# A change to a kernel

A Trainium2 kernel in raw Bass. Each change is traced through the code before it is run; then its result is given, and at the end why.

## The inputs

From the reference program:

~~~python
kernel_name = 'mk_adaln_d1_jaxref_r8_d071d9'
_drawn_inputs = setup_inputs
def setup_inputs(seed: int=0):
    np.random.seed(seed)
    _w = jnp.asarray
    def _L0_attn_setup():
        import jax, jax.numpy as jnp
        import numpy as np
        BLOCK_H = 32
        BLOCK_W = 32
        N_FEAT = 512
        K_FEAT = 512
        key = jax.random.key(seed)
        k1, k2, k3 = jax.random.split(key, 3)
        data = jax.random.normal(k1, (4, 128, K_FEAT), dtype=jnp.float32)
        weight = jax.random.normal(k2, (N_FEAT, K_FEAT), dtype=jnp.float32) * 0.02
        nb, kb = (N_FEAT // BLOCK_H, K_FEAT // BLOCK_W)
        block_pattern = jax.random.randint(k3, (nb, kb), 0, 2, dtype=jnp.int32)
        mask = jnp.repeat(jnp.repeat(block_pattern, BLOCK_H, axis=0), BLOCK_W, axis=1)
        return {'data': data, 'weight': weight, 'mask': mask}
    _L0_attn_in = _L0_attn_setup()
    def _L0_ffn_setup():
        import jax, jax.numpy as jnp
        import numpy as np
        HIDDEN = 512
        INTER = 1376
        SPARSITY = 0.5
        def _ternary_weight(key, out_dim, in_dim, sparsity):
            k_mask, k_sign = jax.random.split(key)
            nonzero = jax.random.bernoulli(k_mask, 1.0 - sparsity, (out_dim, in_dim))
            sign = jnp.where(jax.random.bernoulli(k_sign, 0.5, (out_dim, in_dim)), 1.0, -1.0)
            return (nonzero * sign).astype(jnp.float32)
        key = jax.random.key(seed)
        kx, kg, ku, kd, ksg, ksu, ksd = jax.random.split(key, 7)
        x = jax.random.normal(kx, (4, 256, HIDDEN), dtype=jnp.float32)
        Wg = _ternary_weight(kg, INTER, HIDDEN, SPARSITY)
        Wu = _ternary_weight(ku, INTER, HIDDEN, SPARSITY)
        Wd = _ternary_weight(kd, HIDDEN, INTER, SPARSITY)
        ag = jax.random.uniform(ksg, (INTER,), dtype=jnp.float32, minval=0.5, maxval=1.5) / np.sqrt(HIDDEN)
        au = jax.random.uniform(ksu, (INTER,), dtype=jnp.float32, minval=0.5, maxval=1.5) / np.sqrt(HIDDEN)
        ad = jax.random.uniform(ksd, (HIDDEN,), dtype=jnp.float32, minval=0.5, maxval=1.5) / np.sqrt(INTER)
        return {'x': x, 'Wg': Wg, 'Wu': Wu, 'Wd': Wd, 'ag': ag, 'au': au, 'ad': ad}
    _L0_ffn_in = _L0_ffn_setup()
    _L0_c = _w((lambda *s: np.random.randn(*s).astype(np.float32) * 0.05)(2, 512))
    _L0_wmod = _w((lambda *s: np.random.randn(*s).astype(np.float32) * 0.05)(512, 6 * 512) * 512 ** (-0.5))
    _d = {'L0_attn_data': _L0_attn_in['data'], 'L0_attn_weight': _L0_attn_in['weight'], 'L0_attn_mask': _L0_attn_in['mask'], 'L0_ffn_Wg': _L0_ffn_in['Wg'], 'L0_ffn_Wu': _L0_ffn_in['Wu'], 'L0_ffn_Wd': _L0_ffn_in['Wd'], 'L0_ffn_ag': _L0_ffn_in['ag'], 'L0_ffn_au': _L0_ffn_in['au'], 'L0_ffn_ad': _L0_ffn_in['ad'], 'L0_c': _L0_c, 'L0_wmod': _L0_wmod}
    _x0 = _d['L0_attn_data']
    _d['L0_attn_data'] = jax.random.normal(jax.random.fold_in(jax.random.key(seed), 1), (2, 512, 512), dtype=_x0.dtype)
    del _x0
    return _d
def setup_inputs(seed=0):
    import zlib
    import numpy as np
    out = dict(_drawn_inputs(seed))
    spreads = {}
    factors = {'L0_ffn_ag': 3.044, 'L0_ffn_au': 3.55, 'L0_ffn_ad': 3.581}
    for name, (base, spread) in spreads.items():
        noise = np.random.default_rng([zlib.crc32(name.encode()), seed]).standard_normal(out[name].shape)
        drawn = base * np.exp(spread * noise) if base else spread * noise
        out[name] = jnp.asarray(drawn.astype(out[name].dtype))
    for name, factor in factors.items():
        out[name] = (out[name] * factor).astype(out[name].dtype)
    return out
~~~

## The kernel

This version passes the check below. Parts that the changes do not touch are left out, as marked.

~~~python
from contextlib import ExitStack
import concourse.bass as bass
from concourse import mybir
F32 = mybir.dt.float32
F32R = mybir.dt.float32r
I32 = mybir.dt.int32
U16 = mybir.dt.uint16
U8 = mybir.dt.uint8
ALU = mybir.AluOpType
ACT = mybir.ActivationFunctionType
AX_X = mybir.AxisListType.X
AX_XY = mybir.AxisListType.XY
P = 128
D = 512
KT = D // P
NB = 2
TT = 4
SEQ = TT * P
F = 1376
C = -(-F // P)
FT = F - (C - 1) * P
BLK = 32
NBLK = D // BLK
EPS = 1e-5
GATE_MIN = 0.25
STEPS = NB * C
WARM_UP = 17
BY_POOL = TT
SETS = 4
SET_OF = [0, 1, 1, 2]
GATE_AT = 2 * KT
BLK_BANK = [7, 6, 7, 7]
MOST = 3 * KT
H1_CHUNK = C + -NB * KT * SEQ // (3 * D)
TURN_CHUNK = H1_CHUNK - 4
GRP = P // BLK
XN_FIRST = 2 * TT
MOVES = [(i, j) for i in range(P // BLK) for j in range(P // BLK) if i != j]
BY_SYNC = 7
LAG = 2
FIRST_ALONE = [0, 3]
HELD = 4
HALF = D // 2
SHIFT = BLK + NB
CHECKS_AT = {0: 1, 1: 1, 2: 1, 3: 1, 4: 1, 5: 1}
GROUPS = [(0, 4), (4, C - HELD), (C - HELD, C)]
GROUP_OF = [g for g, (a, b) in enumerate(GROUPS) for _ in range(a, b)]
def gu_bank(s, u):
    return 3 if (s, u) == (1, 1) else (2 * s + u + 2) % 3
def adaln_block(nc, x, att_w, att_mask, cond, mod_ln1, mod_ln2, mod_gate, w_gu, w_gu_tail, w_down,
                scales, scales_tail, down_scale, out):
    with ExitStack() as ctx:
        def sb(name, shape, dt=F32):
            return ctx.enter_context(nc.sbuf_tensor(name, shape, dt))
        def sem(name):
            return ctx.enter_context(nc.semaphore(name))
        xt = sb("xt", [P, NB * TT, D])
        xn = sb("xn", [P, TT, D])
        ht = sb("ht", [P, NB, KT, 2, SEQ], F32R)
        hbuf = sb("hbuf", [P, 2, SEQ])
        awork = sb("awork", [P, KT, D])
        maskt = sb("maskt", [P, KT, D], I32)
        in_split = sb("in_split", [P, 3, 2, D], F32R)
        modw = sb("modw", [P, 3, KT, D])
        rows = sb("rows", [P, 3, P])
        wffn = sb("wffn", [P, C, 3 * D])
        whi_gu = sb("whi_gu", [P, 2, 2 * D], F32R)
        whi_dn = sb("whi_dn", [P, 3, D], F32R)
        junk = sb("junk", [P, 3 * D], U8)
        scal = sb("scal", [P, C, 2])
        adc = sb("adc", [P, KT])
        gcol = sb("gcol", [P, 2, KT, NB])
        gscr = sb("gscr", [P, 2, KT, NB])
        gfin = sb("gfin", [P, 2, BLK])
        gturn = sb("gturn", [P, 2, BLK])
        gate_line = nc.dram_tensor("gate_line", (2, NB, KT, P), F32, kind="Internal").ap()
        condt = sb("condt", [P, KT, NB])
        sc = sb("sc", [P, KT, MOST * SHIFT])
        ident = sb("ident", [P, P])
        blkones = sb("blkones", [P, P])
        onerow = sb("onerow", [P, 1])
        onecol = sb("onecol", [P, 1])
        msum = sb("msum", [P, KT, NBLK])
        keep = sb("keep", [P, KT, NBLK])
        colv = sb("colv", [P, 2, KT, NB])
        modc = sb("modc", [P, 2, KT, 4])
        bns = sb("bns", [P, 2 * NB, TT, 6])
        mv = sb("mv", [P, 2 * NB, TT, 2])
        veps = sb("veps", [P, 2 * NB, TT])
        rstd = sb("rstd", [P, 2 * NB, TT])
        mhalf = sb("mhalf", [P, TT])
        chk = sb("chk", [P, C])
        flagv = sb("flagv", [P, len(GROUPS)], F32R)
        onecol_r = sb("onecol_r", [P, 2], F32R)
        flags = sb("flags", [1, len(GROUPS)], I32)
        gates = maskt[:, :, :].bitcast(F32)
        early = wffn[:, TURN_CHUNK:H1_CHUNK, :].rearrange("p c n -> p (c n)")
        xq0 = early[:, 0:TT * D].rearrange("p (j n) -> p j n", n=TT * P)
        xb0 = early[:, TT * D:2 * TT * D].rearrange("p (i n) -> p i n", n=D)
        xturn = early[:, 2 * TT * D:3 * TT * D].rearrange("p (k s) -> p k s", s=SEQ)
        xq = modw[:, 0, :, :].rearrange("p t (j k c) -> p t j k c", j=P // BLK, k=KT)
        xb = modw[:, 1, :, :].rearrange("p t (i k c) -> p t i k c", i=P // BLK, k=KT)
        h1 = wffn[:, H1_CHUNK:C, :].rearrange("p c n -> p (c n)")[:, 0:NB * KT * SEQ]\
            .rearrange("p (b k t) -> p b k t", b=NB, k=KT)
        silu_g = awork[:, 0:2, :]
        inner = awork[:, 2:4, :]
        def raw_gu(c, u, k):
            return wffn[:, c, (u * KT + k) * P:(u * KT + k + 1) * P]
        def raw_d(c):
            return wffn[:, c, 2 * D:3 * D]
        def whi_d(s):
            return ht[:, 0, 1, 0, :] if s == STEPS - 1 else whi_dn[:, s % 3, :]
        def inner_part(s, part):
            return ht[:, 0, 0, part, :] if s == STEPS - 1 else in_split[:, s % 3, part, :]
        bank = [ctx.enter_context(nc.psum_tensor(f"bank{i}", [P, D], F32)) for i in range(8)]
# ... lines 116 to 119 left out
        d_mask = [sem(f"d_mask{k}") for k in range(KT)]
        d_ln2 = [sem(f"d_ln2_{k}") for k in range(2)]
        d_gate = [sem(f"d_gate{k}") for k in range(2)]
        d_ffn = [sem(f"d_ffn{c}") for c in range(C)]
# ... lines 124 to 130 left out
        silu_c = sem("silu_c")
        rows_done = sem("rows_done")
        rows_copied = sem("rows_copied")
        cols_done = sem("cols_done")
# ... lines 135 to 168 left out
        flag_done = sem("flag_done")
        flag_ok = sem("flag_ok")
        ones_r_ok = sem("ones_r_ok")
# ... lines 172 to 175 left out
        silu_ok = sem("silu_ok")
        inner_ok = sem("inner_ok")
        in_hi = sem("in_hi")
        in_lo = sem("in_lo")
        down_mm = sem("down_mm")
        acc_mm = sem("acc_mm")
        acc_read = sem("acc_read")
        out_ok = sem("out_ok")
        out_last = sem("out_last")
        half_mm = sem("half_mm")
        half_read = sem("half_read")
        def wait_down(eng, s):
            if s % C == C - 1:
                eng.wait_ge(acc_mm, TT * (s // C + 1))
            else:
                eng.wait_ge(down_mm, s - s // C + 1)
        def move_first(eng, n):
            i, j = MOVES[n]
            eng.dma_start(xb0[BLK * j:BLK * (j + 1), i, :], xq0[BLK * i:BLK * (i + 1), j, :])\
               .then_inc(d_turn[j], 16)
        def store_gate(eng, layer):
            eng.wait_ge(gturn_ok, layer + 1)
            line = gate_line[layer].rearrange("b k i -> (b k) i")
            for g in range(GRP):
                eng.dma_start(line[:, g * BLK:(g + 1) * BLK], gturn[BLK * g:BLK * g + NB * KT, layer, :])\
                   .then_inc(d_line[layer], 16)
        block = ctx.enter_context(nc.Block())
        @block.sync
        def _(sp):
            for t in range(TT):
                sp.dma_start(xt[:, t, :], x[t * P:(t + 1) * P, :]).then_inc(d_x[t], 16)
            def load_mask(k):
                sp.dma_start(maskt[:, k, :], att_mask[k * P:(k + 1) * P, :]).then_inc(d_mask[k], 16)
            def load_ln1(k):
                sp.dma_start(modw[:, k // 2, 2 * (k % 2):2 * (k % 2) + 2, :], mod_ln1[k])\
                  .then_inc(d_ln1[k], 16)
            def load_att(k):
                sp.dma_start(awork[:, k, :], att_w[k * P:(k + 1) * P, :]).then_inc(d_att[k], 16)
            def load_x(t):
                sp.dma_start(xt[:, t, :], x[t * P:(t + 1) * P, :]).then_inc(d_x[t], 16)
            load_mask(0)
            load_ln1(0)
            load_att(0)
            load_ln1(1)
            load_ln1(2)
            load_mask(1)
            load_att(1)
            for t in range(TT, NB * TT):
                load_x(t)
            load_mask(2)
            load_att(2)
            load_ln1(3)
            sp.dma_start(modw[:, 2, :, :], mod_gate[0]).then_inc(d_gate[0], 16)
            load_mask(3)
            load_att(3)
            sp.wait_ge(rows_done, 2)
            sp.dma_start(modw[:, 0, :, :], mod_ln2[0]).then_inc(d_ln2[0], 16)
            sp.wait_ge(xn_ok, XN_FIRST + TT)
            for n in range(BY_SYNC):
                move_first(sp, n)
            sp.wait_ge(rows_done, 3)
            sp.dma_start(modw[:, 1, :, :], mod_ln2[1]).then_inc(d_ln2[1], 16)
            sp.dma_start(modw[:, 2, :, :], mod_gate[1]).then_inc(d_gate[1], 16)
            for c in range(C):
                if c == TURN_CHUNK:
                    sp.wait_ge(h_ok, 2 * TT)
                if c == H1_CHUNK:
                    sp.wait_ge(att_done, NB * TT)
                if c < C - 1:
                    sp.dma_start(wffn[:, c, 0:2 * D], w_gu[c]).then_inc(d_ffn[c], 16)
                    sp.dma_start(raw_d(c), w_down[c * P:(c + 1) * P, :]).then_inc(d_ffn[c], 16)
                else:
                    sp.wait_ge(tail_zero, 1)
                    sp.dma_start(wffn[:, c, 0:2 * D].rearrange("p (n i) -> p n i", i=P)[:, :, 0:FT],
                                 w_gu_tail).then_inc(d_ffn[c], 16)
                    sp.dma_start(wffn[0:FT, c, 2 * D:3 * D], w_down[c * P:F, :])\
                      .then_inc(d_ffn[c], 16)
            sp.wait_ge(xn_ok, XN_FIRST + 3 * TT)
            for j in range(P // BLK):
                for i in range(P // BLK):
                    sp.dma_start(modw[BLK * j:BLK * (j + 1), 1, :, i * P:(i + 1) * P],
                                 modw[BLK * i:BLK * (i + 1), 0, :, j * P:(j + 1) * P]).then_inc(d_blocks[j], 16)
            store_gate(sp, 1)
            sp.wait_ge(d_line[1], 16 * GRP)
            sp.wait_ge(msum_ok, KT)
            sp.dma_start(gates[:, NB:2 * NB, :].rearrange("p b n -> p (b n)"),
                         gate_line[1].rearrange("b k i -> (b k i)").partition_broadcast(P))\
              .then_inc(d_gates, 16)
            for n in range(BY_POOL):
                sp.wait_ge(out_ok, n + 1)
                sp.dma_start(out[n * P:(n + 1) * P, :], xt[:, n, :]).then_inc(d_out, 16)
            sp.wait_ge(d_out, 16 * (NB * TT + 1))
        @block.gpsimd
        def _(pool):
            pool.memset(ident[:, :], 0.0).then_inc(ident_z, 1)
            pool.memset(mhalf[:, :], -0.5).then_inc(ident_z, 1)
            pool.wait_ge(ident_z, 2)
            pool.affine_select(out=ident[:, :], in_=ident[:, :], compare_op=ALU.not_equal, fill=1.0,
                               base=0, pattern=[[-1, P]], channel_multiplier=1).then_inc(ident_ok, 1)
            def inverse_deviation(q, half):
                two = slice(2 * half, 2 * half + 2)
                pool.wait_ge(veps_ok, 2 * q + half + 1)
                pool.tensor_tensor(rstd[:, q, two], veps[:, q, two], mhalf[:, 0:2], ALU.pow)\
                    .then_inc(rstd_ok, 1)
            def mask_weights(k):
                pool.wait_ge(d_att[k], 16)
                pool.wait_ge(keep_ok, k + 1)
                w = awork[:, k, :].rearrange("p (b i) -> p b i", i=BLK)
                pool.tensor_tensor(w, w, keep[:, k, :].unsqueeze(2).to_broadcast([P, NBLK, BLK]),
                                   ALU.mult).then_inc(masked, 1)
            def add_to_x(b, t):
                n = b * TT + t
                pool.wait_ge(att_read, n + 1)
                pool.tensor_tensor(xt[:, n, :], xt[:, n, :], xn[:, t, :], ALU.add).then_inc(x1_ok, 1)
            inverse_deviation(0, 0)
# ... lines 291 to 310 left out
        def _(act):
# ... lines 312 to 318 left out
            act.activation(sc[:, :, :].rearrange("p j (i m) -> p j i m", m=SHIFT)[:, :, :, 0:NB],
                           condt[:, :, :].unsqueeze(2).to_broadcast([P, KT, MOST, NB]), ACT.Silu)\
               .then_inc(silu_c, 1)
            def copy_rows(n):
                act.wait_ge(rows_done, n + 1)
                if n == 0:
                    act.wait_ge(consts_ok, 6)
                if n == 3:
                    act.wait_ge(cols_done, 1)
                act.activation(rows[:, n % 3, :], bank[2 if n == 3 else 6][:, 0:P], ACT.Identity,
                               bias=onerow[:, 0:1]).then_inc(rows_copied, 1)
            def copy_gate(n, src):
                act.wait_ge(gate_done, n + 1)
                act.wait_ge(msum_ok, KT)
                act.activation(gates[:, n, :], src[:, :], ACT.Copy).then_inc(gate_ok, 1)
            def modulate(n):
                q, k = divmod(n, KT)
                layer, b = divmod(q, NB)
                act.wait_ge(xt_done, n + 1)
                act.wait_ge(modc_ok, SETS if layer else SET_OF[k] + 1)
                if q < 2:
                    dst = h1[:, b, k, :]
                else:
                    dst = hbuf[:, n % 2, :]
                    if n >= 10:
                        act.wait_ge(h_lo, n - 9)
                src = [bank[4 + n % 2][:, :], xturn[:, k, :], bank[n % 2][:, :], xn[:, k, :]][q]
                part = slice(0, SEQ)
                if n in FIRST_ALONE:
                    part = slice(P, SEQ)
                    act.activation(dst[:, 0:P], src[:, 0:P], ACT.Identity,
                                   bias=modc[:, layer, k, 2 + b:3 + b],
                                   scale=modc[:, layer, k, b:b + 1]).then_inc(h_first, 1)
                act.activation(dst[:, part], src[:, part], ACT.Identity,
                               bias=modc[:, layer, k, 2 + b:3 + b],
                               scale=modc[:, layer, k, b:b + 1]).then_inc(h_ok, 1)
            def check_chunk(c):
                act.wait_ge(d_ffn[c], 32)
                if c == C - 1:
                    act.wait_ge(tail_zero, 1)
                if c:
                    act.wait_ge(checked, c)
                low = wffn[:, c, :].bitcast(U16).rearrange("p (n h) -> p n h", h=2)[:, :, 0]
                act.activation(junk[:, :], low, ACT.Copy, accum_out=chk[:, c:c + 1])\
                   .then_inc(checked, 1)
            def round_gu(s):
                act.wait_ge(d_ffn[s % C], 32)
                if s >= 2:
                    act.wait_ge(up_mm, s - 1)
                act.activation(whi_gu[:, s % 2, :], wffn[:, s % C, 0:2 * D], ACT.Copy)\
                   .then_inc(wgu_hi, 1)
            def round_d(s):
                if s == STEPS - 1:
                    act.wait_ge(up_mm, C)
                elif s >= 3:
                    wait_down(act, s - 3)
                act.activation(whi_d(s), raw_d(s % C), ACT.Copy).then_inc(wd_hi, 1)
            check_at = iter(range(C))
            copy_rows(0)
            modulate(0)
            copy_rows(1)
            modulate(1)
            modulate(2)
            act.wait_ge(xn_ok, XN_FIRST + TT)
            move_first(act, BY_SYNC)
            move_first(act, BY_SYNC + 1)
            move_first(act, BY_SYNC + 2)
            move_first(act, BY_SYNC + 3)
            copy_rows(2)
            move_first(act, BY_SYNC + 4)
            modulate(3)
            copy_gate(0, bank[6])
            modulate(4)
            store_gate(act, 0)
            modulate(5)
            modulate(6)
            modulate(7)
            check_chunk(next(check_at))
            act.wait_ge(d_line[0], 16 * GRP)
            act.dma_start(gates[:, 1, :], gate_line[0, 1].rearrange("k i -> (k i)").partition_broadcast(P))\
               .then_inc(d_gate_first, 16)
            check_chunk(next(check_at))
            copy_rows(3)
            check_chunk(next(check_at))
            modulate(8)
            modulate(9)
            check_chunk(next(check_at))
            modulate(10)
            modulate(11)
            round_gu(0)
            check_chunk(next(check_at))
            for s in range(STEPS):
                if s + 1 < STEPS:
                    round_gu(s + 1)
                if s == 0:
                    for _ in range(CHECKS_AT[s]):
                        check_chunk(next(check_at))
                act.wait_ge(gate_mm, s + 1)
                if s == 0:
                    act.wait_ge(d_small, 48)
                if s >= 2:
                    act.wait_ge(inner_ok, s - 1)
                act.activation(silu_g[:, s % 2, :], bank[gu_bank(s, 0)][:, :], ACT.Silu,
                               scale=scal[:, s % C, 0:1]).then_inc(silu_ok, 1)
                round_d(s)
                if s > 0:
                    for _ in range(CHECKS_AT.get(s, 0)):
                        check_chunk(next(check_at))
                if 6 <= s < 10:
                    modulate(6 + s)
            for n in range(BY_POOL, NB * TT - 1):
                act.wait_ge(out_last, n - BY_POOL + 1)
                act.dma_start(out[n * P:(n + 1) * P, :], xt[:, n, :]).then_inc(d_out, 16)
            n = NB * TT - 1
            for i in range(2):
                cols = slice(i * HALF, (i + 1) * HALF)
                act.wait_ge(out_last, n - BY_POOL + 1 + i)
                act.dma_start(out[n * P:(n + 1) * P, cols], xt[:, n, cols]).then_inc(d_out, 16)
        @block.vector
        def _(dve):
            dve.memset(blkones[:, :], 0.0).then_inc(zeroed, 1)
            dve.memset(scal[:, C - 1, :], 0.0).then_inc(zeroed, 1)
            dve.memset(sc[:, :, :], 0.0).then_inc(zeroed, 1)
            dve.memset(gfin[:, :, :], 0.0).then_inc(zeroed, 1)
            dve.wait_ge(zeroed, 3)
            for g in range(P // BLK):
                s = slice(g * BLK, (g + 1) * BLK)
                dve.memset(blkones[s, s], 1.0).then_inc(consts_ok, 1)
            dve.memset(onecol[:, :], 1.0).then_inc(consts_ok, 1)
            scale_rows = ident[:, 0:2 * KT * NB].rearrange("p (k v b) -> p v b k", v=2, b=NB)[:, 0, :, :]
            dve.wait_ge(ident_ok, 1)
            dve.tensor_reduce(onerow[:, :], scale_rows, AX_XY, ALU.add).then_inc(consts_ok, 1)
            def stats(q, t):
                n = q * TT + t
                if q < 2:
                    dve.wait_ge(d_x[n], 16)
                else:
                    dve.wait_ge(x1_ok, n - NB * TT + 1)
                dve.bn_stats(bns[:, q, t, :], xt[:, n % (NB * TT), :]).then_inc(bn_done, 1)
                dve.wait_ge(bn_done, n + 1)
                dve.bn_aggr(mv[:, q, t, :], bns[:, q, t, :]).then_inc(stats_ok, 1)
                if t % 2:
                    dve.wait_ge(stats_ok, n + 1)
                    dve.tensor_scalar(veps[:, q, t - 1:t + 1], mv[:, q, t - 1:t + 1, 1], EPS, None, ALU.add)\
                       .then_inc(veps_ok, 1)
            def normalise_half(half, tiles):
                cols = slice(half * HALF, (half + 1) * HALF)
                for t in tiles:
                    if half == 0 and t % 2 == 0:
                        dve.wait_ge(rstd_ok, t // 2 + 1)
                        dve.wait_ge(stats_ok, t + 2)
                    dve.tensor_scalar(xn[:, t, cols], xt[:, t, cols], mv[:, 0, t, 0:1], rstd[:, 0, t:t + 1],
                                      ALU.subtract, ALU.mult).then_inc(xn_ok, 1)
            def normalise(q, tiles=range(TT)):
# ... lines 473 to 476 left out
                if q == 3:
                    dve.wait_ge(rows_done, SETS)
                for t in tiles:
                    if t % 2 == 0:
# ... lines 481 to 490 left out
            def keep_in_place(j):
                own = slice(BLK * j, BLK * (j + 1))
                dve.wait_ge(xn_ok, XN_FIRST + TT)
                dve.tensor_copy(xb0[own, j, :], xq0[own, j, :]).then_inc(kept_ok, 1)
            def transpose_first(k):
                if k == 0:
                    for j in range(GRP):
                        dve.wait_ge(d_turn[j], 16 * (GRP - 1))
                    dve.wait_ge(kept_ok, GRP)
                    dve.wait_ge(xt_done, TT)
                dve.transpose(xturn[:, k, :].rearrange("p (t i c) -> p i t c", t=TT, c=BLK),
                              xb0.rearrange("p i (t k c) -> p i t k c", t=TT, c=BLK)[:, :, :, k, :])\
                   .then_inc(xt_done, 1)
            def transpose_blocks(k):
                for j in range(P // BLK):
                    dve.wait_ge(d_blocks[j], 16 * (P // BLK))
                dve.wait_ge(xt_done, 3 * TT)
                dve.transpose(xn[:, k, :].rearrange("p (t i c) -> p t i c", t=TT, c=BLK), xb[:, :, :, k, :])\
                   .then_inc(xt_done, 1)
            def sum_mask(k):
                dve.wait_ge(d_mask[k], 16)
                dve.tensor_reduce(msum[:, k, :], maskt[:, k, :].rearrange("p (b i) -> p b i", i=BLK),
                                  AX_X, ALU.add).then_inc(msum_ok, 1)
            def keep_blocks(k):
                dve.wait_ge(blk_done, k + 1)
                dve.tensor_scalar(keep[:, k, :], bank[BLK_BANK[k]][:, 0:NBLK], 0.0, None, ALU.is_gt)\
                   .then_inc(keep_ok, 1)
            def sum_columns(use, src, first, count, dst):
                dve.wait_ge(cols_done, use + 1)
                part = src[:, 0:P].rearrange("p (j r) -> p r j", r=BLK)[:, first * NB:(first + count) * NB, :]
                return dve.tensor_reduce(dst, part, AX_X, ALU.add)
            def mod_columns(n):
                if n == SETS - 1:
                    dst = modc[:, 1, :, :]
                else:
                    dst = modc[:, 0, SET_OF.index(n):SET_OF.index(n) + SET_OF.count(n), :]
                sum_columns(n, bank[3 if n == SETS - 1 else 7], 0, 2 * dst.shape[1],
                            dst.rearrange("p k v -> p (k v)")).then_inc(modc_ok, 1)
            def gate_sums(layer):
                sum_columns(SETS - 2 + layer, bank[3 if layer else 7], GATE_AT, KT,
                            colv[:, layer, :, :].rearrange("p i b -> p (i b)")).then_inc(cols_ok, 1)
            def split(n):
                b, k = divmod(n - NB * KT, KT)
                i = n - NB * KT + 1
                dve.wait_ge(h_ok, n + 1)
                dve.tensor_copy(ht[:, b, k, 0, :], hbuf[:, n % 2, :]).then_inc(h_hi, 1)
                dve.wait_ge(h_hi, i)
                dve.tensor_tensor(ht[:, b, k, 1, :], hbuf[:, n % 2, :],
                                  ht[:, b, k, 0, :].bitcast(F32), ALU.subtract).then_inc(h_lo, 1)
# ... lines 540 to 562 left out
            def gate_linear(b, t):
                n = b * TT + t
                dve.wait_ge(att_done, n + 1)
                dve.wait_ge(xt_done, 3 * TT if b else TT)
                if b:
                    dve.wait_ge(d_gate_first, 16)
                    dve.wait_ge(x1_ok, TT)
                else:
                    dve.wait_ge(gate_ok, 1)
                dve.scalar_tensor_tensor(xn[:, t, :], bank[4 * b + t][:, :], 2.0, gates[:, b, :],
                                         ALU.mult, ALU.mult).then_inc(att_read, 1)
            def flag_vector(g):
                a, z = GROUPS[g]
                dve.wait_ge(checked, z)
                dve.tensor_reduce(flagv[:, g:g + 1], chk[:, a:z], AX_X, ALU.max)\
                   .then_inc(flagv_ok, 1)
            def read_flag(g):
                dve.wait_ge(flag_done, g + 1)
                dve.tensor_scalar(flags[0:1, g:g + 1], bank[3][0:1, 0:1], 0.0, None, ALU.is_gt)\
                   .then_inc(flag_ok, 1)
            def ffn_inner(s):
                c = s % C
                if s == 0:
                    dve.wait_ge(d_small, 48)
                dve.wait_ge(up_mm, s + 1)
                dve.wait_ge(silu_ok, s + 1)
                if s >= 2:
                    dve.wait_ge(in_lo, s - 1)
                dve.scalar_tensor_tensor(inner[:, s % 2, :], bank[gu_bank(s, 1)][:, :],
                                         scal[:, c, 1:2], silu_g[:, s % 2, :],
                                         ALU.mult, ALU.mult).then_inc(inner_ok, 1)
                dve.wait_ge(inner_ok, s + 1)
                if 3 <= s < STEPS - 1:
                    wait_down(dve, s - 3)
                hi, lo = inner_part(s, 0), inner_part(s, 1)
                dve.tensor_copy(hi, inner[:, s % 2, :]).then_inc(in_hi, 1)
                dve.wait_ge(in_hi, s + 1)
                dve.tensor_tensor(lo, inner[:, s % 2, :], hi.bitcast(F32), ALU.subtract)\
                   .then_inc(in_lo, 1)
            def gate_ffn(b, t):
                n = b * TT + t
                dve.wait_ge(acc_mm, n + 1)
                dve.wait_ge(d_gates, 16)
                dve.wait_ge(h_ok, 4 * TT)
                if b:
                    dve.wait_ge(out_ok, TT)
                dve.scalar_tensor_tensor(xn[:, t, :], bank[4 + t][:, :], 2.0, gates[:, 2 + b, :],
                                         ALU.mult, ALU.mult).then_inc(acc_read, 1)
            for t in range(TT):
                stats(0, t)
            sum_mask(0)
            normalise_half(0, range(TT))
            keep_blocks(0)
            mod_columns(0)
            normalise_half(1, range(TT))
            sum_mask(1)
            stats(1, 0)
            mod_columns(1)
            keep_blocks(1)
            stats(1, 1)
            stats(1, 2)
            sum_mask(2)
            stats(1, 3)
            keep_blocks(2)
            normalise(1)
            sum_mask(3)
            for j in range(GRP):
                keep_in_place(j)
            keep_blocks(3)
            mod_columns(2)
            gate_sums(0)
            guard_gate(0)
            transpose_first(0)
            for t in range(TT):
                gate_linear(0, t)
            transpose_first(1)
            transpose_first(2)
            transpose_first(3)
            for t in range(TT):
                stats(2, t)
            normalise(2)
            mod_columns(3)
            gate_sums(1)
            split(8)
            split(9)
            flag_vector(0)
            read_flag(0)
            split(10)
            split(11)
            dve.tensor_copy(onecol_r[:, :], onecol[:, 0:1].to_broadcast([P, 2])).then_inc(ones_r_ok, 1)
            for s in range(STEPS):
                if s == 0:
                    for t in range(TT):
                        gate_linear(1, t)
                for g, (first, _) in enumerate(GROUPS):
                    if s == first - 1:
                        flag_vector(g)
                        read_flag(g)
                ffn_inner(s)
                if s == 0:
                    stats(3, 0)
                    stats(3, 1)
                if s == 1:
                    stats(3, 2)
                    stats(3, 3)
                if s == 2:
                    normalise(3)
                if s == 3:
                    guard_gate(1)
                if 5 <= s < 9:
                    transpose_blocks(s - 5)
                if 6 <= s < 10:
                    split(6 + s)
                if s == C + LAG - 1:
                    for t in range(TT):
                        gate_ffn(0, t)
            for t in range(TT - 1):
                n = TT + t
                gate_ffn(1, t)
                dve.wait_ge(acc_read, n + 1)
                dve.tensor_tensor(xt[:, n, :], xt[:, n, :], xn[:, t, :], ALU.add)\
                   .then_inc(out_last, 1)
            n = NB * TT - 1
            for i, src in enumerate((bank[7], bank[3])):
                cols = slice(i * HALF, (i + 1) * HALF)
                dve.wait_ge(half_mm, i + 1)
                dve.scalar_tensor_tensor(xn[:, TT - 1, cols], src[:, cols], 2.0, gates[:, 3, cols],
                                         ALU.mult, ALU.mult).then_inc(half_read, 1)
                dve.wait_ge(half_read, i + 1)
                dve.tensor_tensor(xt[:, n, cols], xt[:, n, cols], xn[:, TT - 1, cols], ALU.add)\
                   .then_inc(out_last, 1)
        @block.tensor
        def _(pe):
            def mod_rows(blocks, dst):
                for i, (at, source) in enumerate(blocks):
                    for j in range(KT):
                        last = pe.matmul(dst[BLK * j:BLK * (j + 1), 0:P], sc[:, j, at * BLK:(at + 1) * BLK],
                                         source(j), start=(i == 0), stop=(i == len(blocks) - 1))
                last.then_inc(rows_done, 1)
            def ln1_block(k, v):
                m = modw[:, k // 2, 2 * (k % 2):2 * (k % 2) + 2, :].rearrange("p a n -> p (a n)")
                return lambda j: m[:, (2 * j + v) * P:(2 * j + v + 1) * P]
            def modw_block(slot, i):
                return lambda j: modw[:, slot, j, i * P:(i + 1) * P]
            def rows_first():
                pe.wait_ge(silu_c, 1)
                pe.wait_ge(d_ln1[0], 16)
                mod_rows([(v, ln1_block(0, v)) for v in range(2)], bank[6])
            def rows_second():
                pe.wait_ge(d_ln1[1], 16)
                pe.wait_ge(d_ln1[2], 16)
                pe.wait_ge(rows_copied, 1)
                mod_rows([(2 * k + v, ln1_block(k + 1, v)) for k in range(2) for v in range(2)], bank[6])
            def rows_third():
                pe.wait_ge(d_ln1[3], 16)
                pe.wait_ge(d_gate[0], 16)
                pe.wait_ge(rows_copied, 2)
                pe.wait_ge(keep_ok, 2)
                mod_rows([(v, ln1_block(3, v)) for v in range(2)] +
                         [(GATE_AT + i, modw_block(2, i)) for i in range(KT)], bank[6])
            def rows_last():
                pe.wait_ge(d_ln2[0], 16)
                pe.wait_ge(d_ln2[1], 16)
                pe.wait_ge(d_gate[1], 16)
                pe.wait_ge(att_read, 3)
                mod_rows([(KT * slot + i, modw_block(slot, i)) for slot in range(3) for i in range(KT)], bank[2])
            def columns(n):
                pe.wait_ge(rows_copied, n + 1)
                if n == SETS - 1:
                    pe.wait_ge(att_read, 4)
                else:
                    pe.wait_ge(keep_ok, [1, 1, KT][n])
                    if n:
                        pe.wait_ge(modc_ok, n)
                dst = bank[3 if n == SETS - 1 else 7]
                pe.transpose(dst[:, 0:P], rows[:, n % 3, :], ident[:, :]).then_inc(cols_done, 1)
            def mask_blocks(k):
                pe.wait_ge(msum_ok, k + 1)
                pe.wait_ge(consts_ok, 6)
                if k == 1:
                    pe.wait_ge(rows_copied, 2)
                elif k:
                    pe.wait_ge(keep_ok, k)
                    pe.wait_ge(modc_ok, 2)
                pe.matmul(bank[BLK_BANK[k]][:, 0:NBLK], blkones[:, :], msum[:, k, :], start=True, stop=True)\
                  .then_inc(blk_done, 1)
            def transposes(n, tiles=range(TT)):
                q, k = divmod(n, KT)
                dst = bank[4 + n % 2] if q == 0 else bank[n % 2]
                if k == 0:
                    pe.wait_ge(xn_ok, XN_FIRST + TT * q if q else TT)
                if n == 2:
                    pe.wait_ge(xn_ok, XN_FIRST)
                if q == 2 and k < 2:
                    pe.wait_ge(att_read, k + 1)
                elif n >= 2:
                    pe.wait_ge(h_ok, n - 1)
                for t in tiles:
                    last = pe.transpose(dst[:, t * P:(t + 1) * P], xn[:, t, k * P:(k + 1) * P],
                                        ident[:, :])
                if TT - 1 in tiles:
                    last.then_inc(xt_done, 1)
            def linear(b, k, t):
                alone = TT * b + k in FIRST_ALONE
                if t == 0 and alone:
                    pe.wait_ge(h_first, FIRST_ALONE.index(k) + 1)
                if t == (1 if alone else 0):
                    pe.wait_ge(h_ok, TT * b + k + 1)
                if t == 0:
                    if b == 0:
                        pe.wait_ge(masked, k + 1)
                if b == 1 and k == 0:
                    if t < 2:
                        pe.wait_ge(h_ok, 3 + t)
                    if t == 2:
                        pe.wait_ge(gate_ok, 1)
                last = pe.matmul(bank[4 * b + t][:, :], h1[:, b, k, t * P:(t + 1) * P],
                                 awork[:, k, :], start=(k == 0), stop=(k == KT - 1))
                if k == KT - 1:
                    last.then_inc(att_done, 1)
            def flag_sum(g):
                pe.wait_ge(flagv_ok, g + 1)
                if g == 0:
                    pe.matmul(bank[3][0:1, 0:1], flagv[:, 0:1].bitcast(F32), onecol[:, 0:1],
                              start=True, stop=True).then_inc(flag_done, 1)
                    return
                if g == 1:
                    pe.wait_ge(ones_r_ok, 1)
                pe.matmul(bank[3][0:1, 0:2], flagv[:, g:g + 1], onecol_r[:, :], start=True, stop=True)\
                  .then_inc(flag_done, 1)
            general = []
            def load_flag(g):
                pe.wait_ge(flag_ok, g + 1)
                general.append(pe.value_load(flags[0:1, g:g + 1], min_val=0, max_val=1))
            def gate_up_product(s, u, k, part, native):
                b, c = divmod(s, C)
                w = whi_gu[:, s % 2, (u * KT + k) * P:(u * KT + k + 1) * P]
                h = ht[:, b, k, part, :]
                if native:
                    w, h = raw_gu(c, u, k), h.bitcast(F32)
                return pe.matmul(bank[gu_bank(s, u)][:, :], w, h, start=(k == 0 and part == 0),
                                 stop=(k == KT - 1 and part == 1))
            def gate_up_first():
                pe.wait_ge(wgu_hi, 1)
                pe.wait_ge(modc_ok, SETS)
                pe.wait_ge(h_ok, 11)
                def products(native):
                    for k in range(KT):
                        for part in range(2):
                            pe.wait_ge(h_lo if part else h_hi, k + 1)
                            for u in range(2):
                                last = gate_up_product(0, u, k, part, native)
                                if k == KT - 1 and part == 1:
                                    last.then_inc(up_mm if u else gate_mm, 1)
                with pe.If(general[0]):
                    products(True)
                with pe.Else():
                    products(False)
            def gate_up(s):
                b, c = divmod(s, C)
                pe.wait_ge(wgu_hi, s + 1)
                def products(native):
                    for u, done in ((0, gate_mm), (1, up_mm)):
                        if u == 1 and s > 1:
                            pe.wait_ge(silu_ok, s)
                        for k in range(KT):
                            if c == 0 and u == 0:
                                pe.wait_ge(h_lo, TT * b + k + 1)
                            for part in range(2):
                                last = gate_up_product(s, u, k, part, native)
                        last.then_inc(done, 1)
                if s == 1:
                    pe.wait_ge(h_ok, 12)
                else:
                    pe.wait_ge(inner_ok, s - 1)
                with pe.If(general[GROUP_OF[c]]):
                    products(True)
                with pe.Else():
                    products(False)
            def down_half(s, i, native):
                c = s % C
                cols = slice(i * HALF, (i + 1) * HALF)
# ... lines 845 to 851 left out
                if c == C - 1:
                    last.then_inc(half_mm, 1)
                elif i == 1 and s < STEPS - HELD:
                    last.then_inc(down_mm, 1)
            def down_product(s, t, native):
# ... lines 857 to 878 left out
                def products(native):
                    for t in range(TT - b):
                        down_product(s, t, native)
                    if b == 1:
                        for i in range(2):
                            down_half(s, i, native)
# ... lines 885 to 888 left out
            def down_last():
                o, p, a, z = range(STEPS - HELD, STEPS)
                pe.wait_ge(in_lo, a + 1)
                pe.wait_ge(wd_hi, a + 1)
# ... lines 893 to 902 left out
                    for s in (o, p, a, z):
                        down_product(s, 2, native)
                    for i in range(2):
                        for s in (o, p, a, z):
                            down_half(s, i, native)
                with pe.If(general[-1]):
                    products(True)
                with pe.Else():
                    products(False)
            def gate_first():
                pe.wait_ge(gate_m, 1)
                for k in range(KT):
                    last = pe.transpose(bank[6][:, k * P:(k + 1) * P],
                                        gfin[:, 0, k:k + 1].to_broadcast([P, P]), ident[:, :])
                last.then_inc(gate_done, 1)
            pe.wait_ge(ident_ok, 1)
            for _ in range(WARM_UP):
                pe.matmul(bank[0][:, 0:P], ident[:, :], ident[:, :], start=True, stop=True)
            mask_blocks(0)
            rows_first()
            transposes(0, (0, 1))
            columns(0)
            transposes(0, (2, 3))
            transposes(1)
            between = {
                (0, 0): [rows_second],
                (0, 1): [lambda: columns(1), lambda: mask_blocks(1)],
                (0, 2): [lambda: transposes(2)],
                (1, 0): [lambda: mask_blocks(2)],
                (1, 1): [lambda: transposes(3)],
                (2, 1): [rows_third, lambda: mask_blocks(3)],
                (2, 2): [lambda: columns(2)],
                (3, 1): [gate_first],
            }
            for k in range(KT):
                for t in range(TT):
                    linear(0, k, t)
                    for more in between.get((k, t), []):
                        more()
            for k in range(KT):
                for t in range(TT):
                    linear(1, k, t)
                    if (k, t) == (1, 1):
                        rows_last()
                    if (k, t) == (1, 3):
                        columns(SETS - 1)
                    if (k, t) == (2, 0):
                        transposes(8)
                        transposes(9)
                    if (k, t) == (2, 2):
                        transposes(10)
                    if (k, t) == (2, 3):
                        transposes(11)
                        pe.wait_ge(modc_ok, SETS)
                        flag_sum(0)
                    if (k, t) == (3, 3):
                        load_flag(0)
            for s in range(STEPS):
                for g in range(1, len(GROUPS)):
                    if s == GROUPS[g][0]:
                        load_flag(g)
                if s == 0:
                    gate_up_first()
                else:
                    gate_up(s)
                for g in range(1, len(GROUPS)):
                    if s == GROUPS[g][0] - 1:
                        flag_sum(g)
                if LAG <= s < STEPS - HELD + LAG:
                    down(s - LAG)
            down_last()
def kernel(L0_attn_data, L0_attn_weight, L0_attn_mask, L0_ffn_Wg, L0_ffn_Wu, L0_ffn_Wd, L0_ffn_ag,
           L0_ffn_au, L0_ffn_ad, L0_c, L0_wmod):
    import numpy as np
    from concourse import bacc
    from concourse.bass_utils import run_bass_kernel_spmd
    def c_(a):
        return np.ascontiguousarray(a)
    x = np.asarray(L0_attn_data)
    shape = x.shape
    nf = C - 1
    wmod = np.asarray(L0_wmod).reshape(KT, P, 6, D)
    def ln_weights(scale, shift):
        w = wmod[:, :, [scale, shift], :].reshape(KT, P, 2, KT, P)
        return w.transpose(3, 1, 0, 2, 4)
    gu = np.stack([np.asarray(L0_ffn_Wg), np.asarray(L0_ffn_Wu)])
    gu_full = gu[:, :nf * P].reshape(2, nf, P, KT, P).transpose(1, 4, 0, 3, 2)
    gu_tail = gu[:, nf * P:].reshape(2, FT, KT, P).transpose(3, 0, 2, 1)
    sc = np.stack([np.asarray(L0_ffn_ag), np.asarray(L0_ffn_au)])
    ln2 = ln_weights(4, 3).reshape(2, 2, P, KT, 2 * P).transpose(0, 2, 3, 1, 4)
    arrays = {
        "x": c_(x.reshape(NB * SEQ, D)),
        "att_w": c_(np.asarray(L0_attn_weight).T),
        "att_mask": c_(np.asarray(L0_attn_mask).T),
        "cond": c_(np.asarray(L0_c).T.reshape(KT, P, NB).transpose(1, 0, 2)),
        "mod_ln1": c_(ln_weights(1, 0).reshape(KT, P, 2, D)),
        "mod_ln2": c_(ln2.reshape(2, P, KT, D)),
        "mod_gate": c_(wmod[:, :, [2, 5], :].transpose(2, 1, 0, 3)),
        "w_gu": c_(gu_full.reshape(nf, P, 2 * D)),
        "w_gu_tail": c_(gu_tail.reshape(P, 2 * KT, FT)),
        "w_down": c_(np.asarray(L0_ffn_Wd).T),
        "scales": c_(sc[:, :nf * P].reshape(2, nf, P).transpose(2, 1, 0)),
        "scales_tail": c_(sc[:, nf * P:].T),
        "down_scale": c_(np.asarray(L0_ffn_ad).reshape(KT, P).T),
    }
    nc = bacc.Bacc("TRN2", target_bir_lowering=False, num_devices=1)
    args = [nc.dram_tensor(f"in_{name}", a.shape, mybir.dt.from_np(a.dtype), kind="ExternalInput").ap()
            for name, a in arrays.items()]
    args.append(nc.dram_tensor("out_0", (NB * SEQ, D), F32, kind="ExternalOutput").ap())
# ... lines 1012 to 1015 left out
~~~

## The check

Each version is built for the chip and then run in the instruction-level simulator with its race detector on. The run must end, and the outputs must be finite and agree with the reference within bounds. A version can fail by a data race, a semaphore race, a deadlock, NaN or inf, wrong values, a read of memory that it has not written, or a refusal by the build. The simulator fills memory that was never written with NaN and refuses most reads of bytes that still belong to an earlier tile.

## Change 1, to the kernel above

~~~diff
--- before.py
+++ after.py
@@ -43,7 +43,8 @@
 HALF = D // 2
 SHIFT = BLK + NB
 CHECKS_AT = {0: 1, 1: 1, 2: 1, 3: 1, 4: 1, 5: 1}
-GROUPS = [(0, 4), (4, C - HELD), (C - HELD, C)]
+FLAG_VECTOR_AT = {1: 1, 6: 2}
+GROUPS = [(0, 3), (3, C - HELD), (C - HELD, C)]
 GROUP_OF = [g for g, (a, b) in enumerate(GROUPS) for _ in range(a, b)]
 def gu_bank(s, u):
     return 3 if (s, u) == (1, 1) else (2 * s + u + 2) % 3
@@ -228,12 +229,11 @@
             sp.dma_start(modw[:, 2, :, :], mod_gate[0]).then_inc(d_gate[0], 16)
             load_mask(3)
             load_att(3)
-            sp.wait_ge(rows_done, 2)
-            sp.dma_start(modw[:, 0, :, :], mod_ln2[0]).then_inc(d_ln2[0], 16)
             sp.wait_ge(xn_ok, XN_FIRST + TT)
             for n in range(BY_SYNC):
                 move_first(sp, n)
             sp.wait_ge(rows_done, 3)
+            sp.dma_start(modw[:, 0, :, :], mod_ln2[0]).then_inc(d_ln2[0], 16)
             sp.dma_start(modw[:, 1, :, :], mod_ln2[1]).then_inc(d_ln2[1], 16)
             sp.dma_start(modw[:, 2, :, :], mod_gate[1]).then_inc(d_gate[1], 16)
             for c in range(C):
@@ -393,12 +393,11 @@
             modulate(5)
             modulate(6)
             modulate(7)
-            check_chunk(next(check_at))
             act.wait_ge(d_line[0], 16 * GRP)
             act.dma_start(gates[:, 1, :], gate_line[0, 1].rearrange("k i -> (k i)").partition_broadcast(P))\
                .then_inc(d_gate_first, 16)
+            copy_rows(3)
             check_chunk(next(check_at))
-            copy_rows(3)
             check_chunk(next(check_at))
             modulate(8)
             modulate(9)
@@ -406,6 +405,7 @@
             modulate(10)
             modulate(11)
             round_gu(0)
+            check_chunk(next(check_at))
             check_chunk(next(check_at))
             for s in range(STEPS):
                 if s + 1 < STEPS:
@@ -646,19 +646,19 @@
             split(8)
             split(9)
             flag_vector(0)
+            split(10)
             read_flag(0)
-            split(10)
             split(11)
             dve.tensor_copy(onecol_r[:, :], onecol[:, 0:1].to_broadcast([P, 2])).then_inc(ones_r_ok, 1)
             for s in range(STEPS):
                 if s == 0:
                     for t in range(TT):
                         gate_linear(1, t)
-                for g, (first, _) in enumerate(GROUPS):
-                    if s == first - 1:
-                        flag_vector(g)
-                        read_flag(g)
+                if s in FLAG_VECTOR_AT:
+                    flag_vector(FLAG_VECTOR_AT[s])
                 ffn_inner(s)
+                if s in FLAG_VECTOR_AT:
+                    read_flag(FLAG_VECTOR_AT[s])
                 if s == 0:
                     stats(3, 0)
                     stats(3, 1)
@@ -788,6 +788,7 @@
                     return
                 if g == 1:
                     pe.wait_ge(ones_r_ok, 1)
+                    pe.wait_ge(inner_ok, 2)
                 pe.matmul(bank[3][0:1, 0:2], flagv[:, g:g + 1], onecol_r[:, :], start=True, stop=True)\
                   .then_inc(flag_done, 1)
             general = []
@@ -953,6 +954,7 @@
                         transposes(10)
                     if (k, t) == (2, 3):
                         transposes(11)
+                    if (k, t) == (3, 1):
                         pe.wait_ge(modc_ok, SETS)
                         flag_sum(0)
                     if (k, t) == (3, 3):
~~~

### Trace

1. Hunks, in order.
- Constants: adds `FLAG_VECTOR_AT = {1: 1, 6: 2}`; `GROUPS` becomes (0,3),(3,7),(7,11), since C = 11 and HELD = 4. `GROUP_OF` follows.
- Sync: drops `wait_ge(rows_done, 2)` and issues `mod_ln2[0]` into modw slot 0 after `wait_ge(rows_done, 3)`.
- ACT: `copy_rows(3)` goes ahead of all checks (rows slot 0, bank 2), and one `check_chunk` moves behind `round_gu(0)`.
- DVE: `split(10)` and `read_flag(0)` swap; in the step loop `flag_vector` stays ahead of `ffn_inner` and `read_flag` goes behind it, at s = 1 and 6.
- PE `flag_sum(1)`: adds `wait_ge(inner_ok, 2)` (bank 3).
- PE: `flag_sum(0)` and its `modc_ok` wait move from (2,3) to (3,1) of the second linear.

2. Does every chunk still get one check? Before the loop: two after `copy_rows(3)` (chunks 0, 1), one after `modulate(9)` (chunk 2), two after `round_gu(0)` (3, 4). In the loop `CHECKS_AT` gives one each at s = 0..5: chunks 5, 6, 7, 8, 9, 10. The total is 11, so the iterator neither runs out nor leaves a chunk. The junk buffer and `chk` order still rest on `act.wait_ge(checked, c)`.

3. Does the later load of `mod_ln2[0]` hit a reader or form a cycle? Slot 0 held ln1 sets 0 and 1, read by `rows_first` and `rows_second`. `rows_done` at 3 implies both, as the Trainium skill's tensor page has matmuls start and complete in program order. `rows_third` needs d_ln1[3], d_gate[0], rows_copied 2 and keep_ok 2, none of them behind this load. `rows_last` waits for d_ln2[0], d_ln2[1] and d_gate[1], each with its own semaphore at 16. Before that point the sync queue waits only for xn_ok 12, which comes from the earlier `normalise(1)` on DVE. There is no cycle, and the dropped wait is implied by the stronger one.

4. Can `copy_rows(3)` block ACT for ever, now that it comes first? It needs rows_done 4, hence `rows_last` at (k,t) = (1,1) of `linear(1, ...)`. Linear up to there waits for h_ok 6, h_ok 3 and 4, and gate_ok 1; ACT has already issued modulate 0..7 and `copy_gate(0)`. `rows_last` also needs att_read 3, from `gate_linear(0, 0..2)`, which DVE issues before `transpose_first(1)`. That wait is met with nothing from ACT after modulate(7). Rows slot 0 is freed by `act.wait_ge(cols_done, 1)`. Bank 2 is next written by `gate_up_first`, after `columns(3)` waited for rows_copied 4. This move closes.

5. Group 0. `flag_vector(0)` waits for checked 3, and check 2 stands between modulate(9) and modulate(10). modulate(8) and (9) need no split, so DVE blocked there cannot stop them: `if n >= 10: act.wait_ge(h_lo, n - 9)` begins at modulate(10), which asks for h_lo 1, already produced by split(8). Chunk 2 loads ahead of the `TURN_CHUNK` = 4 wait.

6. `split(10)` now precedes `read_flag(0)`. It needs h_ok 11, so xt_done from `transposes(10)` at (2,2), itself waiting for h_ok 9. `transposes(11)` at (2,3) waits for h_ok 10. `flag_sum(0)` at (3,1) needs flagv_ok 1, issued before split(10). `linear(1, 3, t)` waits for h_ok 8 only. Then `read_flag(0)` gets flag_done 1, and `load_flag(0)` at (3,3) gets flag_ok 1. split(11) needs modulate(11), which needs h_lo 2 from split(9). The chain ends.

7. Bank 3 at `flag_sum(0)`: its last readers are `mod_columns(3)` and `gate_sums(1)`, both ahead of `flag_vector(0)` on DVE. The VectorE queue is strict FIFO per the Trainium skill's PSUM page, and no Vector op starts before the pipe of an unheld predecessor empties; `pe.wait_ge(modc_ok, SETS)` plus flagv_ok 1 cover them. The flag's own read is closed by `load_flag(0)` before `gate_up(1)` writes bank 3.

8. Group 1 is the hard case: it now runs one step earlier. By `gu_bank`, (1,1) is bank 3, (1,0) is bank 1, (2,0) is bank 0 and (2,1) is bank 1. `flag_sum(1)` comes after `gate_up(2)`, because GROUPS[1][0] - 1 = 2. Does it overwrite the up product of step 1 before `ffn_inner(1)` has read bank 3? gate_up(2) waits only for wgu_hi 3, inner_ok 1 and silu_ok 2, so nothing there orders it. The new `pe.wait_ge(inner_ok, 2)` does: inner_ok reaches 2 with the `scalar_tensor_tensor` that reads bank 3 at s = 1.

9. Does that wait, with DVE's order, deadlock? DVE at s = 1: `flag_vector(1)` waits for checked 7, that is check 6, on ACT at s = 1 after silu(1) and round_d(1). silu(1) needs gate_mm 2 and has no inner_ok wait (s < 2); round_d(1) has none (s < 3). gate_up(1) needs wgu_hi 2 and h_ok 12. Chunk 6 is below H1_CHUNK = 8 and loads after h_ok 8. So flagv_ok 2 arrives without ffn_inner(1).
Next `ffn_inner(1)` needs up_mm 2 and silu_ok 2, both available, and gives inner_ok 2. Then `read_flag(1)` needs flag_done 2, so gate_up(2): wgu_hi 3 from round_gu(2) at the start of ACT's s = 1 (up_mm 1), inner_ok 1, silu_ok 2. None lies behind `read_flag(1)`. ones_r_ok was issued before the loop. Had `read_flag(1)` stayed ahead of `ffn_inner(1)` there would be a cycle; it does not.

10. First use of the new flag: `load_flag(1)` at s = 3 precedes gate_up(3), where GROUP_OF[3] = 1; gate_up(2) uses general[0], covering chunks 0..2. Appends come in order 0, 1, 2 before each use. `down` starts at s = 2 with chunk 0; its lines are partly left out. `load_flag(1)` waits for flag_ok 2, so bank 3 is free again.

11. Group 2 at s = 6: `flag_vector(2)` needs checked 11, and check 10 is on ACT at s = 5. `flag_sum(2)` follows gate_up(6), needing inner_ok 5 and silu_ok 6; silu(5) precedes. `read_flag(2)` after `ffn_inner(6)` waits for gate_up(6) and `flag_sum(2)`, neither needing inner_ok 7. Its bank 3 predecessor was read under flag_ok 2. `load_flag(2)` at s = 7 closes the read before the final use of bank 3. `transpose_blocks(1)` and split(12) on DVE come later in that trip and gate only chunk 11 onwards.

12. Delayed DVE work: stats(3,2) and (3,3) wait until flag 1 is read. `normalise(3)` at s = 2 feeds no gate_up before s = 11, and gate_up(3..) does not need it. Its omitted lines are untouched.

13. No place yields a fault. The riskiest new access is `flag_sum(1)` writing bank 3 one step after the up product; `pe.wait_ge(inner_ok, 2)` closes it, and the placing of `read_flag` behind `ffn_inner` keeps that wait reachable. Forecast: the version passes, with some doubt left for the lines left out.

Verdict before the run: it passes the check (chance of passing: 91 in 100).

### Result

The version passed the check.

## Why change 1 passed

A near version failed with a data race:

~~~text
PsumBankConflict: PSUM bank conflict (core 0): PE WRITE(bank3) and the earlier DVE READ(bank3) both use PSUM bank 3, partitions 0-31, and nothing orders them: the earlier instruction is DVE instruction #111 and engine PE is only synchronized with DVE instructions through #110.
[cut]
~~~

From that version to this one:

~~~diff
--- before.py
+++ after.py
@@ -789,4 +789,5 @@
                 if g == 1:
                     pe.wait_ge(ones_r_ok, 1)
+                    pe.wait_ge(inner_ok, 2)
                 pe.matmul(bank[3][0:1, 0:2], flagv[:, g:g + 1], onecol_r[:, :], start=True, stop=True)\
                   .then_inc(flag_done, 1)
~~~

The tight spot is bank 3 around step 1. `gu_bank(1, 1)` is 3, so `gate_up(1)` leaves its up product there and `ffn_inner(1)` reads it. The change brings the group boundary to chunk 3, so `flag_sum(1)` writes `bank[3][0:1, 0:2]` right after `gate_up(2)`. That call waits only for `wgu_hi` 3, `inner_ok` 1 and `silu_ok` 2, while `flagv_ok` 2 comes from `flag_vector(1)`, issued ahead of `ffn_inner(1)`. None of these covers the read.

`pe.wait_ge(inner_ok, 2)` does: the second increment sits on the `scalar_tensor_tensor` that reads bank 3. The near version lacks only this line. Its message says PE is synchronized with DVE through #110 while the read is #111; likely #110 is `flag_vector(1)`, #111 that `scalar_tensor_tensor`, and the PE write `flag_sum(1)`.

Before the change, `flag_sum(1)` followed `gate_up(3)`, whose `pe.wait_ge(inner_ok, s - 1)` already gave 2. The wait stays reachable because `read_flag` now follows `ffn_inner`; placed ahead of `ffn_inner(1)` at s = 1, `read_flag(1)` would hold back the increment that PE needs (not run).

The message states the rule: PE and DVE accesses to one bank and partitions 0-31 need an order. The Trainium skill's PSUM page agrees, by bank × quadrant. The simulator's pass does not settle the chip.

The trace in hindsight. Steps 8 and 9 decided it: the bank 3 reader, the new wait, and the absence of a cycle. The near version's message supports step 8.

Step 7 is false in "no Vector op starts before the pipe of an unheld predecessor empties": the Trainium skill's Vector page says a next op that is not held starts earlier, and only a held one waits for every earlier instruction to finish. The step's other ground, `flagv_ok` 1 from a later op on the same in-order queue, remains.

Step 11 is false in "gate only chunk 11 onwards": chunks run 0 to 10, and `split(12)` feeds step 11, which is chunk 0 of the second batch.

Steps 10 and 12 touch left-out lines of `down` and `normalise`; the pass settles that doubt for the simulator only.

To carry over. When a small PSUM write moves to an earlier step, list that bank's last reader on each other engine and check that the writer waits, directly or through another engine's wait, for a count that is reached only with the increment of that reader, of a later compute instruction of its queue, or of a drain behind it. Then check that the reader's engine does not wait for the writer first.
